# A change to a kernel

A Trainium2 kernel in raw Bass. Each change is traced through the code before it is run; then its result is given, and at the end why.

## The inputs

From the reference program:

~~~python
kernel_name = 'mk_adaln_d2_jaxref_r8_0b6299'
~~~

The reference program's inputs, by name, type and shape:

~~~text
L0_attn_x: float32 [2, 1024, 256]
L0_attn_Wq: float32 [256, 256]
L0_attn_bq: float32 [256]
L0_attn_Wk: float32 [256, 256]
L0_attn_bk: float32 [256]
L0_attn_Wv: float32 [256, 256]
L0_attn_bv: float32 [256]
L0_attn_Wo: float32 [256, 256]
L0_attn_bo: float32 [256]
L0_ffn_Wg: float32 [256, 8]
L0_ffn_w1: float32 [8, 256, 896]
L0_ffn_w3: float32 [8, 256, 896]
L0_ffn_w2: float32 [8, 896, 256]
L0_c: float32 [2, 256]
L0_wmod: float32 [256, 1536]
L1_attn_Wq: float32 [256, 256]
L1_attn_Wk: float32 [256, 256]
L1_attn_Wv: float32 [256, 256]
L1_attn_Wo: float32 [256, 256]
L1_attn_gamma: float32 [16]
L1_attn_beta: float32 [16]
L1_ffn_gate_w: float32 [4, 16, 256]
L1_ffn_expert_w: float32 [4, 16, 256, 256]
L1_c: float32 [2, 256]
L1_wmod: float32 [256, 1536]
~~~

## The kernel

This version passes the check below. Parts that the changes do not touch are left out, as marked.

~~~python
from contextlib import ExitStack
import concourse.bass as bass
from concourse import mybir
F32 = mybir.dt.float32
F32R = mybir.dt.float32r
BF16 = mybir.dt.bfloat16
U32 = mybir.dt.uint32
I32 = mybir.dt.int32
ALU = mybir.AluOpType
ACT = mybir.ActivationFunctionType
AX_X = mybir.AxisListType.X
P = 128
D = 256
KC = D // P
B = 2
S = 1024
TB = S // P
T = B * TB
HN = 16
HD = D // HN
NQ = 4
E0 = 8
HID = 896
HC = HID // P
SLOT = 256
# ... lines 26 to 29 left out
STK = 64
# ... lines 31 to 34 left out
C_ID, C_TRI, C_ONE, C_COS, C_SIN = 0, 128, 256, 384, 512
C_THR, C_SLOT, C_SC, C_BE, C_MQ, C_MK, C_W = 640, 648, 672, 673, 801, 929, 1057
class Tally:
    def __init__(self, sem):
        self.sem, self.n, self.at = sem, 0, {}
    def plan(self, label, k=1):
        self.n += k
        self.at[label] = self.n
    def wait(self, eng, label):
        eng.wait_ge(self.sem, self.at[label])
def adaln_kernel(nc, x, cT0, wmod0, wqkv0, bqkv0, wo0, bo0, wg, w1, w3, w2,
                 cT1, wmod1, wqkv1, wo1, gamma, beta, gw1, ew1, consts, out):
    ctx = ExitStack()
    with ctx:
        def sem(name):
            return ctx.enter_context(nc.semaphore(name))
        def tally(name):
            return Tally(sem(name))
        def sb(name, shape, dt, scope=ctx):
            return scope.enter_context(nc.sbuf_tensor(name, shape, dt))
        PS = ctx.enter_context(nc.psum_tensor("PS", [P, 8, 512], F32))
        slot_in = nc.dram_tensor("slot_in", [SLOTS * SLOT, D], F32, kind="Internal").ap()
        slot_out = nc.dram_tensor("slot_out", [SLOTS * SLOT, D], F32, kind="Internal").ap()
        max_rows = nc.dram_tensor("max_rows", [B * NQ, 64, P], F32, kind="Internal").ap()
        X = sb("X", [P, T, D], F32)
        CST = sb("CST", [P, C_W], F32)
        IDB = sb("IDB", [P, P], BF16)
        MQB = sb("MQB", [P, P], BF16)
        MKB = sb("MKB", [P, P], BF16)
        CS = sb("CS", [P, 2, KC, B], F32)
        CB = sb("CB", [P, KC, B, P], F32)
        MOD = sb("MOD", [P, B, 3 * D], F32)
        STAT = sb("STAT", [P, T, 6], F32)
        MV = sb("MV", [P, T, 2], F32)
        SM = sb("SM", [P, 6, T], F32)
        GT2 = sb("GT2", [P, 2, D], F32)
        ident = CST[:, C_ID:C_ID + P]
        sa = ExitStack()
        Q = sb("Q", [P, HN // 2, S], F32R, sa)
        K = [sb("KA", [P, HN // 2, S], F32R, sa), sb("KB", [P, HN // 2, S], F32R, sa)]
        V = sb("V", [P, TB, HN, HD + 1], F32, sa)
        PR = sb("PR", [P, 2, 4, S], F32, sa)
        HTH = sb("HTH", [P, 2, KC, P], F32R, sa)
        HTL = sb("HTL", [P, 2, KC, P], F32R, sa)
        WH = sb("WH", [P, KC, 3 * D], F32R, sa)
        WL = sb("WL", [P, KC, 3 * D], F32R, sa)
        WOH = sb("WOH", [P, KC, D], F32R, sa)
        WOL = sb("WOL", [P, KC, D], F32R, sa)
        BZ = sb("BZ", [P, 3 * D], F32R, sa)
        BOZ = sb("BOZ", [P, D], F32R, sa)
        BE = sb("BE", [P, P], F32R, sa)
        OT = sb("OT", [P, S], F32, sa)
        ON = sb("ON", [P, TB, D], F32, sa)
        GB = sb("GB", [P, 2, HD], F32, sa)
        MP = sb("MP", [P, 4, TB, 2], F32, sa)
        MX = sb("MX", [P, 2, 4, TB], F32, sa)
        MS = sb("MS", [P, 4, 2, TB], F32, sa)
        MT = sb("MT", [64, P], F32, sa)
        RC = sb("RC", [P, 2, 16], F32, sa)
        sa.close()
        flat = PR[:, :, :, :].rearrange("p a b c -> p (a b c)")
        QS = [flat[:, g * 2048:g * 2048 + 1024].rearrange("p (h c) -> p h c", h=HN) for g in range(2)]
# ... lines 97 to 102 stand in the diff
        wraw = flat[:, 0:1536].rearrange("p (k n) -> p k n", k=KC)
        woraw = flat[:, 1536:2048].rearrange("p (k n) -> p k n", k=KC)
        wmraw = flat[:, 2048:3584].rearrange("p (k n) -> p k n", k=KC)
        braw = flat[:, 3584:4352]
        boraw = flat[:, 4352:4608]
        zero_rows = OT[:, 0:2 * D]
        sf = ExitStack()
        HF = sb("HF", [P, T, D], F32, sf)
        WM0 = sb("WM0", [P, KC, 3 * D], F32, sf)
        HG = sb("HG", [P, 2, KC, P], F32, sf)
        WG = sb("WG", [P, KC, E0], F32, sf)
# ... lines 114 to 137 left out
        XT = sb("XT", [P, 2, 2, D], F32, sf)
        XTH = sb("XTH", [P, 2, KC, SLOT], F32R, sf)
        XTL = sb("XTL", [P, 2, KC, SLOT], F32R, sf)
        R13 = sb("R13", [P, 2, KC, HID], F32, sf)
        RW2 = sb("RW2", [P, HC, D], F32, sf)
        H13 = sb("H13", [P, 2, 2, KC, HID], F32R, sf)
        L13 = sb("L13", [P, 2, 2, KC, HID], F32R, sf)
        H2 = sb("H2", [P, 2, HC, D], F32R, sf)
        L2 = sb("L2", [P, 2, HC, D], F32R, sf)
        SI = sb("SI", [P, 2, SLOT], F32, sf)
        GG = sb("GG", [P, 4, SLOT], F32, sf)
        HH = sb("HH", [P, HC, SLOT], F32R, sf)
        HL = sb("HL", [P, HC, SLOT], F32R, sf)
        YO = sb("YO", [P, 2, 2, D], F32, sf)
        sf.close()
        G0 = R13[:, 0, :, :].rearrange("p k n -> p (k n)")[:, 0:4 * D].rearrange("p (a c d) -> p a c d", a=2, c=2)
# ... lines 154 to 160 left out
        HR1 = sb("HR1", [P, 2, D], F32, sg)
        XH = sb("XH", [P, KC, T * P], F32R, sg)
        XL = sb("XL", [P, KC, T * P], F32R, sg)
        AC = sb("AC", [P, 2, T, D], F32, sg)
# ... lines 165 to 167 left out
        LT = sb("LT", [E1, T * P], F32, sg)
# ... lines 169 to 181 left out
        def ln_index(use, t):
            return {("A", 0, 0): 0, ("A", 0, 1): 8, ("F", 0): 16, ("A", 1, 0): 32,
                    ("A", 1, 1): 40, ("F", 1): 48}[use] + t
        USES = [("A", 0, 0), ("A", 0, 1), ("F", 0), ("A", 1, 0), ("A", 1, 1), ("F", 1)]
        UNITS = [(L, b) for L in range(2) for b in range(B)]
        loaded = sem("loaded")
# ... lines 188 to 203 stand in the diff
        tr_done = tally("tr_done")
        ht_hi = tally("ht_hi")
        ht_lo = tally("ht_lo")
        qkv_done = tally("qkv_done")
        q_ready = tally("q_ready")
        v_ready = tally("v_ready")
        stage_init = tally("stage_init")
        stage_hi = tally("stage_hi")
# ... lines 212 to 218 stand in the diff
        ms_tr = tally("ms_tr")
        mt_ready = tally("mt_ready")
# ... lines 221 to 253 left out
        up_gate = sem("up_gate")
        up_hi = sem("up_hi")
        up_lo = sem("up_lo")
# ... lines 257 to 282 left out
        for n in range(4):
            mod_w.plan(n, 16)
            mod_mm.plan(n, B)
            for b in range(B):
# ... lines 287 to 297 stand in the diff
                ht_hi.plan((u, t))
                if u != ("F", 0):
                    ht_lo.plan((u, t))
        for L, b in UNITS:
# ... lines 302 to 304 left out
            for t in range(TB):
                qkv_done.plan((L, b, t))
# ... lines 307 to 312 stand in the diff
                stage_lo.plan((L, b, t), 2)
                for what in ("q", "k"):
                    for h in range(2):
# ... lines 316 to 322 stand in the diff
                return [(0, w)]
            return [(0, 384), (384, 256)] if w == 640 else [(0, 512), (512, w - 512)]
# ... lines 325 to 351 left out
        for L, b in UNITS:
# ... lines 353 to 398 left out
                ln_lo.plan((l, t))
# ... lines 400 to 405 stand in the diff
            for par in range(2):
                sp.sem_inc(y_out[par], 16)
            sp.dma_start(CST[:, :], consts).then_inc(loaded, 16)
            sp.dma_start(CS[:, 0, :, :], cT0.rearrange("(k p) b -> p k b", p=P)).then_inc(loaded, 16)
            sp.dma_start(CS[:, 1, :, :], cT1.rearrange("(k p) b -> p k b", p=P)).then_inc(loaded, 16)
            sp.dma_start(X[:, :, :], x.rearrange("(t p) d -> p t d", p=P)).then_inc(loaded, 16)
            def attention_loads(L):
                wm, w, wo = (wmod0, wqkv0, wo0) if L == 0 else (wmod1, wqkv1, wo1)
                sp.dma_start(wmraw, wm[:, 0:3 * D].rearrange("(k p) n -> p k n", p=P)).then_inc(mod_w.sem, 16)
                sp.dma_start(wraw, w.rearrange("(k p) n -> p k n", p=P)).then_inc(w_load.sem, 16)
                sp.dma_start(woraw, wo.rearrange("(k p) n -> p k n", p=P)).then_inc(w_load.sem, 16)
# ... lines 417 to 501 left out
        def _(pool):
            def stage(L, b):
                if b == 0:
                    if L == 1:
                        x_new.wait(pool, ("F", 0, T - 1))
                    pool.memset(V[:, :, :, HD:HD + 1], 1.0).then_inc(stage_init.sem, 1)
                    stage_init.wait(pool, (L, "ones"))
                    pool.memset(K[0][STK:P, :, :].bitcast(F32), 0.0).then_inc(stage_init.sem, 1)
                    stage_init.wait(pool, (L, "KA"))
                    pool.memset(K[1][0:STK, :, :].bitcast(F32), 0.0).then_inc(stage_init.sem, 1)
                    stage_init.wait(pool, (L, "KB"))
                    w_ready.wait(pool, L)
                    mod_mm.wait(pool, 2 * L)
                else:
                    pv_done.wait(pool, (L, 0, "pv", NQ - 1, TB - 1))
                for g in range(2):
# ... lines 518 to 525 stand in the diff
                for c in range(2):
                    pool.indirect_dma_start(slot_in[:, :], bass.IndirectOffsetOnAxis(ap=IX[:, c, t:t + 1], axis=0),
                                            HF[:, t, :], None).then_inc(scattered, 16)
            def low_slot_weights(s, par):
                pool.wait_ge(dn_mm, s + 1)
                for n in (1, 2):
                    for h, (raw, hi, lo) in enumerate(split_steps(n, par)):
                        pool.wait_ge(ws_hi[n], s * 2 + (h + 1))
                        pool.tensor_tensor(lo, raw, hi.bitcast(F32), ALU.subtract).then_inc(ws_lo[n], 1)
# ... lines 535 to 540 left out
            for t in range(T):
                if t >= 2:
                    pool.wait_ge(g_used, t - 1)
                for c in range(2):
                    pool.indirect_dma_start(G0[:, t % 2, c, :], None, slot_out[:, :],
# ... lines 546 to 552 stand in the diff
                    _, g, k, j = st
# ... lines 554 to 558 left out
            x_new.wait(pool, ("A", 1, 1, TB - 1))
            for l in range(L1N):
# ... lines 561 to 563 left out
                with pool.Fori(0, PAIRS // 2, 1) as i:
                    for par in range(2):
# ... lines 566 to 568 left out
                        pool.tensor_tensor(EL[:, par, :, :, :], ER[:, par, :, :, :],
                                           EH[:, par, :, :, :].bitcast(F32), ALU.subtract).then_inc(er_lo, 1)
        @block.scalar
        def _(act):
            act.wait_ge(loaded, 64)
# ... lines 574 to 581 stand in the diff
                act.activation(SM[:, 1, 0:n], SM[:, 0, 0:n], ACT.Sqrt).then_inc(sq_out.sem, 1)
            def transposed_hi(use, t):
                tr_done.wait(act, (use, t))
                if use == ("F", 0):
                    if t >= 2:
                        act.wait_ge(lg_mm, t - 1)
                    dst = HG[:, t % 2, :, :]
                elif use == ("F", 1):
                    dst = XH[:, :, t * P:(t + 1) * P]
                else:
                    if t >= 2:
                        qkv_done.wait(act, use[1:] + (t - 2,))
                    dst = HTH[:, t % 2, :, :]
                act.activation(dst, PS[:, t % 2, 0:D].rearrange("p (k c) -> p k c", k=KC),
                               ACT.Copy).then_inc(ht_hi.sem, 1)
            def project(L, b):
                root(("A", L, b))
                stage_init.wait(act, (L, b))
                for s in range(TB + 3):
                    if s < TB:
                        transposed_hi(("A", L, b), s)
                    if 0 <= s - 1 < TB:
                        t = s - 1
# ... lines 605 to 610 stand in the diff
                            fm_in.wait(act, (b, t))
                            act.activation(FS[:, 1, :], FS[:, 0, :], ACT.Sqrt).then_inc(fm_out.sem, 1)
                        q_ready.wait(act, (L, b, t))
                        if t >= 2:
                            stk_tr.wait(act, (L, b, t - 2, "k", 1))
                        src = TQ[t % 2].rearrange("p (a h c) -> p a h c", a=2, h=HN)
                        for a, dst in ((0, QS[t % 2][:, :, 0:2 * HD].rearrange("p h (r c) -> p h r c", r=2)),
                                       (1, KS[t % 2][:, :, 0:4 * HD].rearrange("p h (r c) -> p h r c", r=4)[:, :, 0:3:2, :])):
                            act.activation(dst.bitcast(F32R), src[:, a, :, None, :].to_broadcast([P, HN, 2, HD]),
                                           ACT.Copy).then_inc(stage_hi.sem, 1)
                    if 0 <= s - 3 < TB:
                        t = s - 3
                        for h in range(2):
                            stk_tr.wait(act, (L, b, t, "q", h))
# ... lines 625 to 630 stand in the diff
                    if st[0] == "st" and not (L == 1 and st[3] == 3):
                        _, g, k, j = st
                        st_done.wait(act, key)
# ... lines 634 to 640 stand in the diff
                                       scale=0.25).then_inc(p_act.sem, 1)
                    if st[0] == "pv" and st[2] == TB - 1:
# ... lines 643 to 645 left out
                        if key == (0, 0, "pv", 0, TB - 1):
# ... lines 647 to 656 stand in the diff
            root(("F", 0))
            for t in range(T):
                transposed_hi(("F", 0), t)
            act.wait_ge(gate_in, 1)
            act.activation(WT[:, 0, :], WT[:, 1, :], ACT.Exp).then_inc(gate_exp, 1)
            def high_slot_weights(s, par, n, h):
                act.wait_ge(wr_load[n], s * 16 + 16)
                act.wait_ge(dn_mm, s + 1)
                raw, hi, _ = split_steps(n, par)[h]
                act.activation(hi, raw, ACT.Copy).then_inc(ws_hi[n], 1)
            def high_slot_rows(s, par):
                act.wait_ge(xs_tr, s + 1)
                act.activation(XTH[:, par, :, :], PS[:, 6, :].rearrange("p (k c) -> p k c", k=KC), ACT.Copy).then_inc(xs_hi, 1)
            def hidden_silu(s, c):
                act.wait_ge(up_mm, s * HC + (c + 1))
                act.activation(SI[:, c % 2, :], PS[:, c % 4, 0:SLOT], ACT.Silu).then_inc(up_silu, 1)
            def hidden_high(s, c):
                act.wait_ge(up_gate, s * HC + (c + 1))
                act.activation(HH[:, c, :], GG[:, c % 4, :], ACT.Copy).then_inc(up_hi, 1)
            for n in range(3):
                for h in range(2):
                    high_slot_weights(0, 0, n, h)
            high_slot_rows(0, 0)
            with act.Fori(0, (SLOTS - 1) // 2, 1) as i:
                for par in range(2):
                    s = i * 2 + par
                    for c in range(HC):
# ... lines 684 to 705 left out
            for l in range(L1N):
# ... lines 707 to 711 left out
                def high_pair(n, par, count):
                    act.wait_ge(er_load[par], count)
                    act.wait_ge(ex_mm, n * T + T)
                    act.activation(EH[:, par, :, :, :], ER[:, par, :, :, :], ACT.Copy).then_inc(er_hi, 1)
# ... lines 716 to 720 left out
                for t in range(T if l < L1N - 1 else 0):
                    ln_tr.wait(act, (l, t))
                    act.activation(XH[:, :, t * P:(t + 1) * P], PS[:, t % 2, 0:D].rearrange("p (k c) -> p k c", k=KC),
# ... lines 724 to 734 stand in the diff
            dve.memset(PS[:, 4:6, :], 0.0).then_inc(psum_zero, 1)
            dve.memset(BZ[:, :].bitcast(F32), 0.0).then_inc(cvt, 1)
            dve.memset(BOZ[:, :].bitcast(F32), 0.0).then_inc(cvt, 1)
            dve.memset(MP[:, :, :, :], -BIG).then_inc(cvt, 1)
            dve.wait_ge(loaded, 64)
            dve.tensor_copy(IDB[:, :], ident).then_inc(cvt, 1)
            dve.tensor_copy(MQB[:, :], CST[:, C_MQ:C_MQ + P]).then_inc(cvt, 1)
            dve.tensor_copy(MKB[:, :], CST[:, C_MK:C_MK + P]).then_inc(cvt, 1)
            dve.tensor_copy(BE[:, :], CST[:, C_BE:C_BE + P]).then_inc(cvt, 1)
# ... lines 744 to 748 left out
            def modulation(n):
                mod_mm.wait(dve, n)
                for b in range(B):
                    src = PS[:, 4 + 2 * b:6 + 2 * b, :].rearrange("p a c -> p (a c)")
                    gate = src[:, 2 * D:3 * D]
                    dve.tensor_copy(MOD[:, b, 0:D], src[:, 0:D]).then_inc(mod_ready.sem, 1)
                    dve.tensor_scalar(MOD[:, b, D:2 * D], src[:, D:2 * D], 1.0, None, ALU.add).then_inc(mod_ready.sem, 1)
                    dve.tensor_scalar(GT2[:, 1, :], gate, 0.0, 2.0, ALU.is_ge, ALU.mult)
                    link(dve.tensor_scalar(GT2[:, 0, :], gate, -1.0, None, ALU.mult))
                    link(dve.tensor_tensor(GT2[:, 0, :], gate, GT2[:, 0, :], ALU.max))
                    link(dve.tensor_scalar(GT2[:, 0, :], GT2[:, 0, :], 0.25, None, ALU.max))
# ... lines 760 to 773 stand in the diff
                link(dve.tensor_scalar(tmp, tmp, -0.5, 1.5, ALU.mult, ALU.add))
                link(dve.tensor_tensor(y, y, tmp, ALU.mult))
            def statistics(use):
                t0, n = (0, T) if use[0] == "F" else (use[2] * TB, TB)
                if use != ("A", 0, 0):
                    before = {("A", 0, 1): ("A", 0, 0, TB - 1), ("F", 0): ("A", 0, 1, TB - 1), ("A", 1, 0): ("F", 0, T - 1),
# ... lines 780 to 784 left out
                for t in range(n):
                    last = dve.bn_aggr(MV[:, t, :], STAT[:, t, :])
                link(last)
                dve.tensor_scalar(SM[:, 0, 0:n], MV[:, 0:n, 1], LN_EPS, None, ALU.add).then_inc(sq_in.sem, 1)
# ... lines 789 to 804 stand in the diff
                          else (HTH[:, t % 2, :, :], HTL[:, t % 2, :, :]))
                dve.tensor_tensor(lo, PS[:, t % 2, 0:D].rearrange("p (k c) -> p k c", k=KC), hi.bitcast(F32),
# ... lines 807 to 812 stand in the diff
                dve.tensor_tensor(TA.rearrange("p (h c) -> p h c", c=HD), src,
                                  cos[:, None, :].to_broadcast([P, 2 * HN, HD]), ALU.mult)
                tb = TB_.rearrange("p (h c) -> p h c", c=HD)
                for o in range(2):
                    last = dve.tensor_tensor(tb[:, :, o:HD:2], src[:, :, 1 - o:HD:2],
                                             sin[:, None, o:HD:2].to_broadcast([P, 2 * HN, HD // 2]), ALU.mult)
# ... lines 819 to 847 stand in the diff
                        transposed_lo(use, s - 1)
                    if 0 <= s - 2 < TB:
                        (feature_map if L else rotate)(b, s - 2)
                    if 0 <= s - 3 < TB:
# ... lines 852 to 868 stand in the diff
                    if st[0] == "max":
                        _, g, i, j = st
                        for c, (c0, w) in enumerate(max_chunks(i)):
                            max_mm.wait(dve, key + (c,))
                            dve.tensor_reduce(MP[:, j, i, c:c + 1], PS[:, 6 + ring[key + (c,)] % 2, 0:w], AX_X,
                                              ALU.max).then_inc(max_red.sem, 1)
                    elif st[0] == "msc":
# ... lines 876 to 880 left out
                        dve.tensor_tensor(MS[:, :, 1, :].bitcast(F32R), MX[:, 1, :, :], MS[:, :, 0, :],
                                          ALU.subtract).then_inc(ms_ready.sem, 1)
# ... lines 883 to 887 left out
                    elif st[0] == "st" and L == 1 and st[3] == 3:
                        _, g, k, j = st
                        st_done.wait(dve, key)
# ... lines 891 to 897 stand in the diff
                        link(dve.tensor_scalar(dst, src, 0.0625, None, ALU.mult))
                        dve.tensor_tensor(dst, src, dst, ALU.mult).then_inc(p_dve.sem, 1)
                    elif st[0] == "otr":
# ... lines 901 to 904 left out
                        src = PS[:, 6 + ring[key] % 2, :].rearrange("p (t j c) -> p t j c", t=4, j=4)
# ... lines 906 to 914 left out
                for t in range(TB + 1):
                    if t < TB:
# ... lines 917 to 919 left out
                        src = PS[:, 6 + ring[(L, b, "ont", t)] % 2, 0:D].rearrange("p (k c) -> p k c", k=KC)
# ... lines 921 to 941 left out
            link(dve.memset(OF[:, :], 0.0))
# ... lines 943 to 949 stand in the diff
                last = dve.max(T8[:, t, :], LG[:, t, 0:E0])
# ... lines 951 to 953 left out
            link(dve.tensor_tensor(WT[:, 1, :], T8[:, :, 1], T8[:, :, 0], ALU.subtract))
# ... lines 955 to 990 left out
            def low_slot_weights(s, par, h):
                dve.wait_ge(ws_hi[0], s * 2 + (h + 1))
                raw, hi, lo = split_steps(0, par)[h]
                dve.tensor_tensor(lo, raw, hi.bitcast(F32), ALU.subtract).then_inc(ws_lo[0], 1)
            def low_slot_rows(s, par):
                dve.wait_ge(xs_hi, s + 1)
                dve.tensor_tensor(XTL[:, par, :, :], PS[:, 6, :].rearrange("p (k c) -> p k c", k=KC),
                                  XTH[:, par, :, :].bitcast(F32), ALU.subtract).then_inc(xs_lo, 1)
            def hidden_gate(s, c):
                dve.wait_ge(up_silu, s * HC + (c + 1))
                if c >= 4:
                    dve.wait_ge(up_lo, s * HC + (c - 3))
                dve.tensor_tensor(GG[:, c % 4, :], PS[:, c % 4, SLOT:2 * SLOT], SI[:, c % 2, :], ALU.mult).then_inc(up_gate, 1)
            def hidden_low(s, c):
                dve.wait_ge(up_hi, s * HC + (c + 1))
                dve.tensor_tensor(HL[:, c, :], GG[:, c % 4, :], HH[:, c, :].bitcast(F32), ALU.subtract).then_inc(up_lo, 1)
            def slot_output(s, par, pair):
                dve.wait_ge(dn_mm, s + 3)
                dve.wait_ge(y_out[par], pair * 16 + 16)
                dve.tensor_copy(YO[:, par, :, :], PS[:, 4:6, 0:D]).then_inc(y_evac, 1)
# ... lines 1011 to 1034 left out
            for t in range(T):
                dve.wait_ge(gathered[t % 2], 32 * (t // 2 + 1))
                link(dve.tensor_scalar(GT[:, 0, :], G0[:, t % 2, 0, :], W01[:, 0, t:t + 1], None, ALU.mult))
                dve.scalar_tensor_tensor(out=GT[:, 1, :], in0=G0[:, t % 2, 1, :], scalar=W01[:, 1, t:t + 1], in1=GT[:, 0, :],
                                         op0=ALU.mult, op1=ALU.add).then_inc(g_used, 1)
                dve.wait_ge(g_used, t + 1)
                link(dve.tensor_tensor(GT2[:, 0, :], GT[:, 1, :], MOD[:, t // TB, 2 * D:3 * D], ALU.mult))
# ... lines 1042 to 1047 stand in the diff
                attend(L, b)
            modulation(3)
            dve.wait_ge(gw_hi, 1)
            dve.tensor_tensor(GWL[:, :, :, :], GR[:, :, :, :], GWH[:, :, :, :].bitcast(F32), ALU.subtract).then_inc(gw_lo, 1)
# ... lines 1052 to 1058 stand in the diff
                gt_tr.wait(dve, l)
                link(dve.tensor_copy(LGT[:, :, :], PS[:, 6, 0:T * E1].rearrange("p (t e) -> p t e", t=T)))
# ... lines 1061 to 1063 left out
                dve.tensor_tensor(EX[:, :, :], LGT[:, :, :], M8[:, :, 0:1].to_broadcast([P, T, E1]),
                                  ALU.subtract).then_inc(gt_max.sem, 1)
# ... lines 1066 to 1104 left out
        def _(pe):
            pe.sem_inc(dn_mm, 2)
            pe.sem_inc(ex_mm, 2 * T)
            def exact(out_, pairs, first=True, last=True):
                for n, (a, w) in enumerate(pairs):
                    ins = pe.matmul(out_, a, w, start=first and n == 0, stop=last and n == len(pairs) - 1,
                                    skip_group_check=True)
                return ins
            def modulation(n):
# ... lines 1114 to 1116 left out
                for b in range(B):
                    for c, (c0, width) in enumerate(((0, 512), (512, 256))):
                        for k in range(KC):
                            ins = pe.matmul(PS[:, 4 + 2 * b + c, 0:width], CB[:, k, b, :], w[:, k, c0:c0 + width],
                                            start=k == 0, stop=k == KC - 1)
                    ins.then_inc(mod_mm.sem, 1)
            def normalised_transposes(use, t, h):
# ... lines 1124 to 1126 left out
                for k in range(KC):
                    ins = pe.transpose(PS[:, t % 2, k * P:(k + 1) * P], h[:, k * P:(k + 1) * P], ident)
                ins.then_inc(tr_done.sem, 1)
            def project(L, b):
                use = ("A", L, b)
                w_ready.wait(pe, L)
                for s in range(TB + 3):
                    if s < TB:
                        normalised_transposes(use, s, HR[s % 2])
                    if 0 <= s - 1 < TB:
                        t = s - 1
                        ht_lo.wait(pe, (use, t))
                        if t >= 2:
                            q_ready.wait(pe, (L, b, t - 2))
# ... lines 1141 to 1150 stand in the diff
                        stage_lo.wait(pe, (L, b, t))
                        for n, (what, src) in enumerate((("q", QS), ("k", KS))):
                            for h in range(2):
# ... lines 1154 to 1167 stand in the diff
                    ring_read[n - 2][0].wait(pe, ring_read[n - 2][1])
            def attend(L, b):
                for st in STEPS[L]:
                    key = (L, b) + st
                    if st[0] == "max":
                        _, g, i, j = st
                        pair, keys = 2 * g + j // 2, K[j % 2]
                        for c, (c0, w) in enumerate(max_chunks(i)):
# ... lines 1176 to 1178 left out
                            ins = pe.matmul(PS[:, 6 + n % 2, 0:w], Q[:, pair, i * P:(i + 1) * P], keys[:, pair, c0:c0 + w],
                                            start=True, stop=not last, skip_group_check=True)
                            if last:
                                ins = pe.matmul(PS[:, 6 + n % 2, w - P:w], IDB[:, :], MQB[:, :], start=False, stop=True,
# ... lines 1183 to 1190 left out
                    elif st[0] == "st":
# ... lines 1192 to 1201 left out
                        for c in range(2):
# ... lines 1203 to 1207 left out
                            ins = pe.matmul(PS[:, bank, lo - 512 * c:512], keys[:, pair, k * P:(k + 1) * P], Q[:, pair, lo:hi],
                                            start=True, stop=not masked, skip_group_check=True)
                            if masked:
                                ins = pe.matmul(PS[:, bank, lo - 512 * c:lo - 512 * c + P], IDB[:, :], MKB[:, :],
# ... lines 1212 to 1415 left out
~~~

## The check

Each version is built for the chip and then run in the instruction-level simulator with its race detector on. The run must end, and the outputs must be finite and agree with the reference within bounds. A version can fail by a data race, a semaphore race, a deadlock, NaN or inf, wrong values, a read of memory that it has not written, or a refusal by the build. The simulator fills memory that was never written with NaN and refuses most reads of bytes that still belong to an earlier tile.

## Change 1, to the kernel above

~~~diff
--- before.py
+++ after.py
@@ -97,6 +97,7 @@
         KS = [flat[:, g * 2048 + 1024:g * 2048 + 2048].rearrange("p (h c) -> p h c", h=HN) for g in range(2)]
         TA = flat[:, 4096:4608]
         TB_ = flat[:, 4608:5120]
+        SQ = [TA, TB_]
         TQ = [flat[:, 5120 + 512 * g:5632 + 512 * g] for g in range(2)]
         HR = [flat[:, 6144 + 256 * g:6400 + 256 * g] for g in range(2)]
         FS = flat[:, 6656:6912].rearrange("p (a b) -> p a b", b=32)
@@ -188,16 +189,20 @@
         cvt = sem("cvt")
         psum_zero = sem("psum_zero")
         chain = sem("chain")
+        pool_chain = sem("pool_chain")
+        stats_ready = tally("stats_ready")
         silu_c = sem("silu_c")
         cb_ready = sem("cb_ready")
         mod_w = tally("mod_w")
         mod_mm = tally("mod_mm")
         mod_ready = tally("mod_ready")
         w_load = tally("w_load")
+        w_folded = sem("w_folded")
         w_hi = tally("w_hi")
         w_ready = tally("w_ready")
         sq_in = tally("sq_in")
         sq_out = tally("sq_out")
+        fm_sq = tally("fm_sq")
         fm_in = tally("fm_in")
         fm_out = tally("fm_out")
         h_ready = tally("h_ready")
@@ -212,7 +217,8 @@
         stage_lo = tally("stage_lo")
         stk_tr = tally("stk_tr")
         stk_q = tally("stk_q")
-        stk_k = tally("stk_k")
+        stk_ka = tally("stk_ka")
+        stk_kb = tally("stk_kb")
         max_mm = tally("max_mm")
         max_red = tally("max_red")
         ms_ready = tally("ms_ready")
@@ -287,11 +293,12 @@
                 mod_ready.plan((n, b), 3)
         for L in range(2):
             w_load.plan(L, 16 * 4)
-            w_hi.plan(L, 4 if L == 0 else 2)
-            w_ready.plan(L, 4 if L == 0 else 2)
+            w_hi.plan(L, 4 if L == 0 else 3)
+            w_ready.plan(L, 4 if L == 0 else 3)
         for u in USES:
             sq_in.plan(u)
             sq_out.plan(u)
+            stats_ready.plan(u)
             for t in range(T if u[0] == "F" else TB):
                 h_ready.plan((u, t))
                 tr_done.plan((u, t))
@@ -307,6 +314,7 @@
                 q_ready.plan((L, b, t))
                 v_ready.plan((L, b, t))
                 if L == 1:
+                    fm_sq.plan((b, t))
                     fm_in.plan((b, t))
                     fm_out.plan((b, t))
                 stage_hi.plan((L, b, t), 2)
@@ -316,7 +324,8 @@
                         stk_tr.plan((L, b, t, what, h))
                 for h in range(2):
                     stk_q.plan((L, b, t, h))
-                    stk_k.plan((L, b, t, h), 2)
+                    stk_ka.plan((L, b, t, h))
+                    stk_kb.plan((L, b, t, h))
         def max_chunks(i):
             w = (i + 1) * P
             if w <= 512:
@@ -400,6 +409,21 @@
         def st_index(L, b, st):
             _, g, k, j = st
             return (L * B + b) * NQ * TB * 4 + g * 32 + k * 4 + j
+        def normalised(eng, use, t, h, steps_done):
+            t0 = 0 if use[0] == "F" else use[2] * TB
+            b = (t0 + t) // TB
+            if t >= 2 and use != ("F", 0):
+                tr_done.wait(eng, (use, t - 2))
+            steps_done(eng.tensor_scalar(h, X[:, t0 + t, :], SM[:, 2, t:t + 1], SM[:, 4, t:t + 1], ALU.mult, ALU.add))
+            steps_done(eng.tensor_tensor(h, h, MOD[:, b, D:2 * D], ALU.mult))
+            eng.tensor_tensor(h, h, MOD[:, b, 0:D], ALU.add).then_inc(h_ready.sem, 1)
+        class Links:
+            def __init__(self, eng, sem_):
+                self.eng, self.sem, self.n = eng, sem_, 0
+            def __call__(self, ins):
+                self.n += 1
+                ins.then_inc(self.sem, 1)
+                self.eng.wait_ge(self.sem, self.n)
         block = ctx.enter_context(nc.Block())
         @block.sync
         def _(sp):
@@ -518,8 +542,24 @@
                     pool.memset(QS[g][:, :, MH:STK], 0.0).then_inc(stage_init.sem, 1)
                     pool.memset(KS[g][:, :, MH:MH + 2], 1.0).then_inc(stage_init.sem, 1)
                     pool.memset(KS[g][:, :, MH + 2:STK], 0.0).then_inc(stage_init.sem, 1)
-            stage(0, 0)
-            stage(0, 1)
+            link = Links(pool, pool_chain)
+            def project(L, b):
+                stage(L, b)
+                stats_ready.wait(pool, ("A", L, b))
+                mod_ready.wait(pool, (2 * L, b))
+                for s in range(TB + 2):
+                    if s < TB:
+                        normalised(pool, ("A", L, b), s, HR[s % 2], link)
+                    if s >= 2:
+                        t = s - 2
+                        stage_hi.wait(pool, (L, b, t))
+                        src = TQ[t % 2].rearrange("p (a h c) -> p a h c", a=2, h=HN)
+                        pool.tensor_tensor(QS[t % 2][:, :, 2 * HD:3 * HD].bitcast(F32R), src[:, 0, :, :], QS[t % 2][:, :, 0:HD],
+                                           ALU.subtract).then_inc(stage_lo.sem, 1)
+                        pool.tensor_tensor(KS[t % 2][:, :, HD:2 * HD].bitcast(F32R), src[:, 1, :, :], KS[t % 2][:, :, 0:HD],
+                                           ALU.subtract).then_inc(stage_lo.sem, 1)
+            project(0, 0)
+            project(0, 1)
             pool.wait_ge(idx_ready, 3)
             pool.wait_ge(zeroed, 16 * SLOTS)
             for t in range(T):
@@ -546,7 +586,7 @@
                                             bass.IndirectOffsetOnAxis(ap=IX[:, c, t:t + 1], axis=0)
                                             ).then_inc(gathered[t % 2], 16)
             for b in range(B):
-                stage(1, b)
+                project(1, b)
                 for st in STEPS[1]:
                     if st[0] != "st":
                         continue
@@ -574,8 +614,13 @@
             act.activation(CS[:, :, :, :], CS[:, :, :, :], ACT.Silu).then_inc(silu_c, 1)
             def high_weights(L):
                 w_load.wait(act, L)
+                if L == 1:
+                    act.wait_ge(w_folded, 3)
                 act.activation(WH[:, :, :], wraw, ACT.Copy).then_inc(w_hi.sem, 1)
                 act.activation(WOH[:, :, :], woraw, ACT.Copy).then_inc(w_hi.sem, 1)
+                act.activation(BZ[0:2, :], braw[0:2, :], ACT.Copy).then_inc(w_hi.sem, 1)
+                if L == 0:
+                    act.activation(BOZ[0:2, :], boraw[0:2, :], ACT.Copy).then_inc(w_hi.sem, 1)
             def root(use):
                 n = T if use[0] == "F" else TB
                 sq_in.wait(act, use)
@@ -605,6 +650,10 @@
                         qkv_done.wait(act, (L, b, t))
                         act.activation(V[:, t, :, 0:HD], PS[:, 4 + t % 2, 0:D].rearrange("p (h c) -> p h c", h=HN),
                                        ACT.Copy).then_inc(v_ready.sem, 1)
+                        if L == 1:
+                            if t >= 2:
+                                fm_in.wait(act, (b, t - 2))
+                            act.activation(SQ[t % 2], PS[:, 2 + t % 2, :], ACT.Square).then_inc(fm_sq.sem, 1)
                     if 0 <= s - 2 < TB:
                         t = s - 2
                         if L == 1:
@@ -625,6 +674,11 @@
                             act.activation(Q[:, 4 * h:4 * h + 4, t * P:(t + 1) * P],
                                            PS[:, 6 + h, :].rearrange("p (a c) -> p a c", a=4),
                                            ACT.Copy).then_inc(stk_q.sem, 1)
+                        for h in range(2):
+                            stk_tr.wait(act, (L, b, t, "k", h))
+                            act.activation(K[0][0:STK, 4 * h:4 * h + 4, t * P:(t + 1) * P],
+                                           PS[0:STK, 6 + h, :].rearrange("p (a c) -> p a c", a=4),
+                                           ACT.Copy).then_inc(stk_ka.sem, 1)
             def attend(L, b):
                 for st in STEPS[L]:
                     key = (L, b) + st
@@ -634,7 +688,7 @@
                         if g or k >= 2:
                             pv_done.wait(act, (L, b, "pv") + ((g, k - 2) if k >= 2 else (g - 1, k + 6)))
                         else:
-                            stk_k.wait(act, (L, b, TB - 1, 1))
+                            stk_kb.wait(act, (L, b, TB - 1, 1))
                         bank = 2 * (st_index(L, b, st) % 2)
                         src = PS[:, bank:bank + 2, :].rearrange("p a c -> p (a c)")[:, k * P:S]
                         act.activation(PR[:, k % 2, j, k * P:S], src, ACT.Exp if L == 0 else ACT.Square,
@@ -647,10 +701,8 @@
                             act.wait_ge(zeroed, 16 * SLOTS)
                         act.activation(OT[:, :], PS[:, 4:6, :].rearrange("p a c -> p (a c)"),
                                        ACT.Copy).then_inc(o_evac.sem, 1)
+            act.wait_ge(cvt, 6)
             high_weights(0)
-            act.wait_ge(cvt, 6)
-            act.activation(BZ[0:2, :], braw[0:2, :], ACT.Copy).then_inc(w_hi.sem, 1)
-            act.activation(BOZ[0:2, :], boraw[0:2, :], ACT.Copy).then_inc(w_hi.sem, 1)
             for L, b in UNITS[:2]:
                 project(L, b)
                 attend(L, b)
@@ -724,11 +776,7 @@
                                    ACT.Copy).then_inc(ln_hi.sem, 1)
         @block.vector
         def _(dve):
-            links = [0]
-            def link(ins):
-                links[0] += 1
-                ins.then_inc(chain, 1)
-                dve.wait_ge(chain, links[0])
+            link = Links(dve, chain)
             dve.sem_inc(ev_b, T)
             dve.sem_inc(y_evac, 1)
             dve.memset(zero_rows, 0.0).then_inc(zero_t, 1)
@@ -760,14 +808,27 @@
                     dve.scalar_tensor_tensor(out=MOD[:, b, 2 * D:3 * D], in0=GT2[:, 1, :], scalar=-1.0,
                                              in1=GT2[:, 0, :], op0=ALU.add, op1=ALU.mult).then_inc(mod_ready.sem, 1)
                     mod_ready.wait(dve, (n, b))
+            def fold_feature_map():
+                w_load.wait(dve, 1)
+                heads = {k: wraw[:, k, 0:2 * D].rearrange("p (h c) -> p h c", c=HD) for k in range(KC)}
+                for k in range(KC):
+                    link(dve.tensor_tensor(heads[k], heads[k], GB[:, 0, None, :].to_broadcast([P, 2 * HN, HD]), ALU.mult))
+                    link(dve.tensor_reduce(FS[:, k, :], heads[k], AX_X, ALU.add))
+                    dve.scalar_tensor_tensor(out=heads[k], in0=FS[:, k, :, None].to_broadcast([P, 2 * HN, HD]), scalar=-1.0 / HD,
+                                             in1=heads[k], op0=ALU.mult, op1=ALU.add).then_inc(w_folded, 1)
+                dve.memset(braw[0:2, 2 * D:3 * D], 0.0)
+                link(dve.tensor_reduce(FS[:, KC, 0:1], GB[:, 1, :], AX_X, ALU.add))
+                link(dve.tensor_scalar(FS[:, KC, 1:2], FS[:, KC, 0:1], -1.0 / HD, None, ALU.mult))
+                dve.tensor_scalar(braw[0:2, 0:2 * D].rearrange("p (h c) -> p h c", c=HD),
+                                  GB[0:2, 1, None, :].to_broadcast([2, 2 * HN, HD]), FS[0:2, KC, 1:2], None,
+                                  ALU.add).then_inc(w_folded, 1)
             def low_weights(L):
                 w_hi.wait(dve, L)
                 dve.tensor_tensor(WL[:, :, :], wraw, WH[:, :, :].bitcast(F32), ALU.subtract).then_inc(w_ready.sem, 1)
                 dve.tensor_tensor(WOL[:, :, :], woraw, WOH[:, :, :].bitcast(F32), ALU.subtract).then_inc(w_ready.sem, 1)
-                if L == 0:
-                    for dst, raw in ((BZ, braw), (BOZ, boraw)):
-                        dve.scalar_tensor_tensor(out=dst[0:2, :], in0=dst[0:2, :].bitcast(F32), scalar=CST[0:2, C_SC:C_SC + 1],
-                                                 in1=raw[0:2, :], op0=ALU.mult, op1=ALU.add).then_inc(w_ready.sem, 1)
+                for dst, raw in ((BZ, braw), (BOZ, boraw))[:2 - L]:
+                    dve.scalar_tensor_tensor(out=dst[0:2, :], in0=dst[0:2, :].bitcast(F32), scalar=CST[0:2, C_SC:C_SC + 1],
+                                             in1=raw[0:2, :], op0=ALU.mult, op1=ALU.add).then_inc(w_ready.sem, 1)
             def refine(y, v, tmp):
                 link(dve.tensor_tensor(tmp, y, y, ALU.mult))
                 link(dve.tensor_tensor(tmp, tmp, v, ALU.mult))
@@ -789,16 +850,9 @@
                 sq_out.wait(dve, use)
                 link(dve.reciprocal(SM[:, 2, 0:n], SM[:, 1, 0:n]))
                 refine(SM[:, 2, 0:n], SM[:, 0, 0:n], SM[:, 3, 0:n])
-                link(dve.scalar_tensor_tensor(out=SM[:, 4, 0:n], in0=MV[:, 0:n, 0], scalar=-1.0, in1=SM[:, 2, 0:n],
-                                              op0=ALU.mult, op1=ALU.mult))
-            def normalised(use, t, h):
-                t0 = 0 if use[0] == "F" else use[2] * TB
-                b = (t0 + t) // TB
-                if t >= 2 and use != ("F", 0):
-                    tr_done.wait(dve, (use, t - 2))
-                link(dve.tensor_scalar(h, X[:, t0 + t, :], SM[:, 2, t:t + 1], SM[:, 4, t:t + 1], ALU.mult, ALU.add))
-                link(dve.tensor_tensor(h, h, MOD[:, b, D:2 * D], ALU.mult))
-                dve.tensor_tensor(h, h, MOD[:, b, 0:D], ALU.add).then_inc(h_ready.sem, 1)
+                dve.scalar_tensor_tensor(out=SM[:, 4, 0:n], in0=MV[:, 0:n, 0], scalar=-1.0, in1=SM[:, 2, 0:n],
+                                         op0=ALU.mult, op1=ALU.mult).then_inc(stats_ready.sem, 1)
+                stats_ready.wait(dve, use)
             def transposed_lo(use, t):
                 ht_hi.wait(dve, (use, t))
                 hi, lo = ((XH[:, :, t * P:(t + 1) * P], XL[:, :, t * P:(t + 1) * P]) if use == ("F", 1)
@@ -807,6 +861,8 @@
                                   ALU.subtract).then_inc(ht_lo.sem, 1)
             def rotate(b, t):
                 qkv_done.wait(dve, (0, b, t))
+                if t:
+                    q_ready.wait(dve, (0, b, t - 1))
                 src = PS[:, 2 + t % 2, :].rearrange("p (h c) -> p h c", c=HD)
                 cos = CST[:, C_COS + t * HD:C_COS + (t + 1) * HD]
                 sin = CST[:, C_SIN + t * HD:C_SIN + (t + 1) * HD]
@@ -819,29 +875,20 @@
                 link(last)
                 dve.tensor_tensor(TQ[t % 2], TA, TB_, ALU.add).then_inc(q_ready.sem, 1)
             def feature_map(b, t):
-                qkv_done.wait(dve, (1, b, t))
-                src = PS[:, 2 + t % 2, :].rearrange("p (h c) -> p h c", c=HD)
-                ta, tb = (v.rearrange("p (h c) -> p h c", c=HD) for v in (TA, TB_))
-                link(dve.tensor_tensor(ta, src, GB[:, 0, None, :].to_broadcast([P, 2 * HN, HD]), ALU.mult))
-                link(dve.tensor_tensor(ta, ta, GB[:, 1, None, :].to_broadcast([P, 2 * HN, HD]), ALU.add))
-                link(dve.tensor_reduce(FS[:, 2, :], ta, AX_X, ALU.add))
-                link(dve.scalar_tensor_tensor(out=tb, in0=FS[:, 2, :, None].to_broadcast([P, 2 * HN, HD]), scalar=-1.0 / HD,
-                                              in1=ta, op0=ALU.mult, op1=ALU.add))
-                link(dve.tensor_tensor(ta, tb, tb, ALU.mult))
-                link(dve.tensor_reduce(FS[:, 3, :], ta, AX_X, ALU.add))
+                fm_sq.wait(dve, (b, t))
+                link(dve.tensor_reduce(FS[:, 3, :], SQ[t % 2].rearrange("p (h c) -> p h c", c=HD), AX_X, ALU.add))
                 dve.tensor_scalar(FS[:, 0, :], FS[:, 3, :], 1.0 / HD, LN_EPS, ALU.mult, ALU.add).then_inc(fm_in.sem, 1)
                 fm_out.wait(dve, (b, t))
                 link(dve.reciprocal(FS[:, 4, :], FS[:, 1, :]))
                 refine(FS[:, 4, :], FS[:, 0, :], FS[:, 5, :])
-                dve.tensor_tensor(TQ[t % 2].rearrange("p (h c) -> p h c", c=HD), tb,
+                dve.tensor_tensor(TQ[t % 2].rearrange("p (h c) -> p h c", c=HD),
+                                  PS[:, 2 + t % 2, :].rearrange("p (h c) -> p h c", c=HD),
                                   FS[:, 4, :, None].to_broadcast([P, 2 * HN, HD]), ALU.mult).then_inc(q_ready.sem, 1)
             def project(L, b):
                 use = ("A", L, b)
                 statistics(use)
                 stage_init.wait(dve, (L, b))
                 for s in range(TB + 3):
-                    if s < TB:
-                        normalised(use, s, HR[s % 2])
                     if 0 <= s - 1 < TB:
                         if s - 1 >= 2:
                             qkv_done.wait(dve, (L, b, s - 3))
@@ -852,17 +899,8 @@
                         t = s - 3
                         for h in range(2):
                             stk_tr.wait(dve, (L, b, t, "k", h))
-                            for e, rows in ((0, slice(0, STK)), (1, slice(STK, P))):
-                                dve.tensor_copy(K[e][rows, 4 * h:4 * h + 4, t * P:(t + 1) * P],
-                                                PS[rows, 6 + h, :].rearrange("p (a c) -> p a c", a=4)).then_inc(stk_k.sem, 1)
-                    if 0 <= s - 2 < TB:
-                        t = s - 2
-                        stage_hi.wait(dve, (L, b, t))
-                        src = TQ[t % 2].rearrange("p (a h c) -> p a h c", a=2, h=HN)
-                        dve.tensor_tensor(QS[t % 2][:, :, 2 * HD:3 * HD].bitcast(F32R), src[:, 0, :, :], QS[t % 2][:, :, 0:HD],
-                                          ALU.subtract).then_inc(stage_lo.sem, 1)
-                        dve.tensor_tensor(KS[t % 2][:, :, HD:2 * HD].bitcast(F32R), src[:, 1, :, :], KS[t % 2][:, :, 0:HD],
-                                          ALU.subtract).then_inc(stage_lo.sem, 1)
+                            dve.tensor_copy(K[1][STK:P, 4 * h:4 * h + 4, t * P:(t + 1) * P],
+                                            PS[STK:P, 6 + h, :].rearrange("p (a c) -> p a c", a=4)).then_inc(stk_kb.sem, 1)
             def attend(L, b):
                 for st in STEPS[L]:
                     key = (L, b) + st
@@ -891,7 +929,7 @@
                         if g or k >= 2:
                             pv_done.wait(dve, (L, b, "pv") + ((g, k - 2) if k >= 2 else (g - 1, k + 6)))
                         else:
-                            stk_k.wait(dve, (L, b, TB - 1, 1))
+                            stk_ka.wait(dve, (L, b, TB - 1, 1))
                         bank = 2 * (st_index(L, b, st) % 2)
                         src = PS[:, bank:bank + 2, :].rearrange("p a c -> p (a c)")[:, k * P:S]
                         dst = PR[:, k % 2, j, k * P:S]
@@ -943,7 +981,7 @@
             modulation(1)
             statistics(("F", 0))
             for t in range(T):
-                normalised(("F", 0), t, HF[:, t, :])
+                normalised(dve, ("F", 0), t, HF[:, t, :], link)
             dve.wait_ge(lg_mm, T)
             link(dve.tensor_copy(LG[:, :, 0:E0], PS[:, 2, 0:T * E0].rearrange("p (t e) -> p t e", t=T)))
             for t in range(T):
@@ -1042,6 +1080,7 @@
                 dve.tensor_tensor(X[:, t, :], X[:, t, :], GT2[:, 0, :], ALU.add).then_inc(x_new.sem, 1)
             spread(1)
             modulation(2)
+            fold_feature_map()
             low_weights(1)
             for L, b in UNITS[2:]:
                 project(L, b)
@@ -1052,7 +1091,7 @@
             statistics(("F", 1))
             for s in range(T + 1):
                 if s < T:
-                    normalised(("F", 1), s, HR1[:, s % 2, :])
+                    normalised(dve, ("F", 1), s, HR1[:, s % 2, :], link)
                 if s:
                     transposed_lo(("F", 1), s - 1)
             for l in range(L1N):
@@ -1141,10 +1180,11 @@
                             v_ready.wait(pe, (L, b, t - 2))
                         qk, v = PS[:, 2 + t % 2, :], PS[:, 4 + t % 2, 0:D]
                         for dst, c0, c1 in ((qk, 0, 2 * D), (v, 2 * D, 3 * D)):
-                            if L == 0:
+                            biased = L == 0 or c0 == 0
+                            if biased:
                                 exact(dst, [(BE[:, :], BZ[:, c0:c1])], last=False)
                             ins = exact(dst, [(a[:, t % 2, k, :], w[:, k, c0:c1]) for k in range(KC)
-                                              for a, w in ((HTH, WH), (HTH, WL), (HTL, WH))], first=L == 1)
+                                              for a, w in ((HTH, WH), (HTH, WL), (HTL, WH))], first=not biased)
                         ins.then_inc(qkv_done.sem, 1)
                     if 0 <= s - 3 < TB:
                         t = s - 3
@@ -1154,14 +1194,16 @@
                                 if what == "k":
                                     stk_q.wait(pe, (L, b, t, h))
                                 elif t:
-                                    stk_k.wait(pe, (L, b, t - 1, h))
+                                    stk_ka.wait(pe, (L, b, t - 1, h))
+                                    stk_kb.wait(pe, (L, b, t - 1, h))
                                 for a in range(4):
                                     pair = 4 * h + a
                                     ins = pe.transpose(PS[:, 6 + h, a * P:(a + 1) * P],
                                                        src[t % 2][:, 2 * pair:2 * pair + 2, :].rearrange("p h c -> p (h c)"),
                                                        ident)
                                 ins.then_inc(stk_tr.sem, 1)
-                stk_k.wait(pe, (L, b, TB - 1, 1))
+                stk_ka.wait(pe, (L, b, TB - 1, 1))
+                stk_kb.wait(pe, (L, b, TB - 1, 1))
                 stk_q.wait(pe, (L, b, TB - 1, 1))
             def ring_free(n):
                 if n >= 2:
~~~

### Trace

1. Hunks in order.
 - `SQ = [TA, TB_]`: a new view of PR columns 4096:5120.
 - New semaphores `pool_chain`, `stats_ready`, `w_folded`, `fm_sq`; `stk_k` is split into `stk_ka` and `stk_kb`.
 - Plans: `w_hi` and `w_ready` for L=1 go from 2 to 3; `stats_ready`, `fm_sq`, `stk_ka` and `stk_kb` are planned.
 - `normalised` becomes engine-generic and `Links` becomes a class.
 - Pool gains `project`: HR, SM, X and MOD, then the low parts of QS and KS.
 - Act: `high_weights` waits `w_folded` 3 and also writes BZ rows 0:2; Square goes to SQ; K[0] rows 0:64 are evacuated from banks 6/7.
 - The `cvt` wait moves ahead of `high_weights(0)`.
 - DVE: `fold_feature_map` rewrites wraw, FS and braw; `low_weights` handles BZ in L=1; `statistics` signals `stats_ready`; `feature_map` is shortened; `rotate` gains a wait; the K[0] copy and the low staging are removed.
 - PE: the bias matmul with BE and BZ now also runs for the qk half in L=1; waits are split over ka and kb.

2. Counts. In L=1 `w_hi` gets WH, WOH, BZ = 3, and L=0 gets 4. `w_ready` in L=1 gets WL, WOL and one stt from `[:2 - L]` = 3. `w_folded` gets 1 for k=0, 1 for k=1 and 1 for braw = 3. All match.

3. HR on Pool. At s=0,1 there is no `tr_done` wait; does older use overlap? `stage` has waited `pv_done` for b=1 or `x_new` for L=1. At s=2 `tr_done` of t=0 is waited. Both dependent steps go through `link`, so each result is waited for before it is read. Closed.

4. SM and MOD. Pool waits `stats_ready` and `mod_ready (2L, b)`. A later rewrite of SM follows the earlier unit's `x_new`, which follows the PE transposes of every h, so Pool's reads are finished. `h_ready` is incremented by Pool and by DVE, but F0 follows A01's output, and Pool in A10 waits for DVE's `stats_ready`. No semaphore race.

5. TQ. DVE no longer reads TQ itself. What orders DVE's write of TQ[t%2] after Pool's read for t-2? For t=4 the write is at s=6. At s=5 DVE evacuated t=2 after `stk_tr (t=2,"k",h)`, and PE had waited `stage_lo` of t=2. Pool is done. The last trip, t=7 at s=9, follows t=5 evacuated at s=8. Closed.

6. Square and `feature_map`. At t=2 Act waits `fm_in (b,0)`, after the reduce of SQ[0] was linked. Act at s needs `fm_in` of s-3, issued by DVE at s-1: no cycle. PE reuses bank 2+t%2 after `q_ready(t-2)`, which follows both the Square and the multiply. FS[:,4] is rewritten after `fm_out(t)`, and Act reached that after `q_ready(t-1)`. Closed.

7. K evacuation. Act reads bank 6+h on partitions 0:64 while DVE reads 64:128. Is that a collision? The PSUM page of the Trainium skill measures different quadrants of one bank as clean. PE's next "q" write waits both ka and kb, and "k" waits `stk_q`. The end of `project` waits all three. No race by that rule.

8. PR reuse at attend. Act waits `stk_kb` of the last tile and has itself waited `stk_tr` and `q_ready`. DVE waits `stk_ka` and has waited `stk_tr`. Pool's low writes precede `stk_tr`. Closed.

9. The fold. `link` separates multiply, reduce and stt. FS rows 0 and 1 hold 32 sums; row KC=2 holds the beta mean. Act reads wraw and braw after 3 increments; DVE returns through `w_hi`. W·gamma minus the head mean, and beta minus its mean, is the intended algebra. braw rows 0:2 cover all 768 columns. Closed as to braw.

10. The L=1 bias matmul: `biased = L == 0 or c0 == 0` makes PE read all 128 rows of `BE[:, :]` and `BZ[:, 0:512]`. Who writes them before L=1? BE is written once by `dve.tensor_copy(BE[:, :], CST[...])` and BZ is zeroed once by `dve.memset(BZ...)`, both at kernel start. In L=1 only rows 0:2 of BZ are rewritten. Both tensors live in scope `sa`, and `sa.close()` precedes scope `sf`, so do `sf` tensors reuse those bytes?

11. Offsets in `sa`, bytes per partition: Q, KA, KB end at 98304; V adds 8704, to 107008; PR 139776; HTH and HTL 143872; WH and WL 156160; WOH and WOL 160256. BZ is 160256..163328, BOZ ends at 164352, BE is 164352..164864.

12. Offsets in `sf`: HF 16384, WM0 22528, HG 24576, WG 24640, then an unseen amount U from the omitted tensors. XT, XTH, XTL add 12288; R13 14336; RW2 7168; H13 and L13 57344; H2 and L2 28672; SI 2048; GG 4096. HH is then 150592+U..157760+U, HL 157760+U..164928+U, and YO ends at 169024+U. With U=0 both BZ and BE lie in HL. With larger U they lie in HL, HH or, further on, the tensors just before. Every U that fits leaves them covered by tensors written in the slot loop.

13. Is there a refill on the way back to L=1? Pool's `stage` redoes V's ones and K's zeros for each L, which confirms the overlap. The printed DVE sequence is `spread(1)`, `modulation(2)`, `fold_feature_map()`, `low_weights(1)`; the latter three write MOD, GT2, wraw, FS, braw, WL, WOL and BZ rows 0:2, not BE. The body of `spread` is left out. Before this change L=1 read neither BE nor BZ, so no earlier code needed a refill.

14. Effect: the two selecting rows of BE are gone, so the centred beta is not added; BE holds expert hidden residue, and BZ rows 2:128 hold residue too. Their product goes into every qk tile of L=1. The bytes were written and are finite, and the accesses are ordered through `x_new` and `w_ready`, so neither a race nor NaN is indicated. q and k are then wrong before the head normalisation and feed the attention and the later routing.

15. Remaining: BZ's L=0 readers precede Act's L=1 write, as WH's do. `act.wait_ge(cvt, 6)` depends only on early DVE work. Neither adds a fault.

16. Weighing: ordering, counts and cycles close. The stale BE and BZ in L=1 are met on every schedule. The forecast is finite wrong values; a refusal because the bytes belong to another tensor is the second possibility, and a small effect (beta near zero) or an unseen refill is the route to a pass.

Verdict before the run: it gives wrong values (chance of passing: 21 in 100).

### Result

The version read memory that it had not written, or went out of bounds.

~~~text
RuntimeError: Attempt to read data for sbuf tensor BE (id: 31) accessed memory that's potentially conflicting with
  - HH (line 54, 
~~~

## Trying a fix

Steps 13 and 14 found this: L=1 reads `BE`, whose bytes 164352..164864 now belong to the message's `HH`. The message is cut after that name. `BZ` rows 2:128 share the slip. Both need refilling between the slot loop and `w_folded` 3, so `fold_feature_map` is the place.

~~~diff
--- before.py
+++ after.py
@@ -811,4 +811,6 @@
             def fold_feature_map():
                 w_load.wait(dve, 1)
+                link(dve.memset(BZ[:, :].bitcast(F32), 0.0))
+                link(dve.tensor_copy(BE[:, :], CST[:, C_BE:C_BE + P]))
                 heads = {k: wraw[:, k, 0:2 * D].rearrange("p (h c) -> p h c", c=HD) for k in range(KC)}
                 for k in range(KC):
~~~

DVE reaches the refill after its last `x_new` step, so the slot readers should be finished. Act writes `BZ[0:2, :]` only after `w_folded` 3, and PE reads both tensors after `w_ready` of L=1. `link` counts itself, so no plan changes. `CST` lies outside the reused scopes. What remains is a fault in the folded algebra or the new L=1 ordering, which the first failure would have hidden. Chance of passing: 84 in 100.

The patched version passed the check.

The run confirms that refilling both tensors lets the check pass; the patched version was not run on a chip. No run tested the `BZ` line alone. That the slot loop's last readers are finished before the refill rests partly on lines left out; the printed lines alone do not show it, and the pass agrees with it. The patch cures the stale data and gives up no part of the change. The cause says "Both need refilling between the slot loop and `w_folded` 3"; that end holds for `BZ`, whose rows 0:2 Act writes next, while `BE` need only precede the `w_ready` that PE waits on.

## Why change 1 failed

The deciding rule is the check's own: it refuses most reads of bytes that still belong to another tensor. `sa.close()` frees the bytes of `sa` for `sf`, so a value written once at the start holds only until the slot loop.

Before the change, `if L == 0:` around the bias matmul kept its reads ahead of that reuse.

By the code, a chip would be harmed too (not run): old expert data would serve as the stationary operand, and its product would enter every L=1 q and k tile.

The trace in hindsight. Steps 10 to 13 reached the cause, and their byte sums recount correctly. Step 14 went wrong in what it drew from "The bytes were written and are finite, and the accesses are ordered". Nothing printed contradicts that premise, but it settles only races and NaN, and the step took wrong values as the first outcome. It did not apply the check's printed sentence that the simulator "refuses most reads of bytes that still belong to an earlier tile". By that sentence the run stops at an L=1 matmul on `BE`, before any output is compared. Step 16 ranked that refusal second although step 12 had already shown the overlap.

Step 12 left the covering tensor open. If tensors stack in declaration order, the named `HH` fits an omitted size U between 6592 and 14272 bytes, since `BE` is at 164352..164864 and `HH` at 150592+U..157760+U. The stale rows 2:128 of `BZ` that step 14 also names are cleared in the patched version by its memset.

To carry over. When a change makes a later phase read a tensor whose scope was closed and reused, check that every row read is rewritten under that name first. If it is not, and the bytes belong to another tensor by then, forecast the checker's refusal of the read ahead of wrong values, as it refuses most such reads.
